# A change to a kernel

A Trainium2 kernel in raw Bass. Each change is traced through the code before it is run; then its result is given, and at the end why.

## The kernel

This version passes the check below. Parts that the changes do not touch are left out, as marked.

~~~python
import concourse.bass as bass
from concourse import mybir
from contextlib import ExitStack
import math
import numpy as np
F32 = mybir.dt.float32
BF16 = mybir.dt.bfloat16
U8 = mybir.dt.uint8
ALU = mybir.AluOpType
ACT = mybir.ActivationFunctionType
AX = mybir.AxisListType.X
AXY = mybir.AxisListType.XY
B, T, D, S = 2, 512, 128, 77
NT = B * T
P = 128
TT = T // P
NTT = NT // P
# ... lines 18 to 36 left out
    def sem(self, name, lane=0):
        return self.sems[self.place[name][0], lane], 1
    def at(self, name, lane=0, round=0):
        engine, i = self.place[name]
        return self.sems[engine, lane], round * self.size[engine] + (i + 1 + self.lead * self.size[engine])
# ... lines 42 to 44 left out
class Core:
    def __init__(self, nc, ctx, dram, layout):
        def sb(name, shape, dt=F32):
            return ctx.enter_context(nc.sbuf_tensor(name, shape, dt))
        self.nc, self.dram, self.layout = nc, dram, layout
        self.x = sb("x_res", [P, B, T])
        self.xn = sb("x_norm", [P, B, T])
        self.y = sb("y", [P, B, T])
        self.cond = sb("condT", [P, B])
        self.ctxT = sb("ctxT", [P, B, S])
# ... lines 55 to 60 stand in the diff
        self.rstd = sb("rstd", [P, B, T])
        self.ps = ctx.enter_context(nc.psum_tensor("ps", [P, 8, 512], F32))
        self.signals = []
    def semaphore(self, name):
        self.signals.append(self.nc.alloc_semaphore(name))
        return self.signals[-1]
    def release(self):
        self.nc.clear_and_free_semaphores(self.signals)
        self.nc.all_engine_barrier()
        self.signals = []
    def weights(self, ctx, pack):
        rows = self.layout[pack]
        whole = ctx.enter_context(self.nc.sbuf_tensor("w_" + pack, [P, sum(n for _, _, n in rows)], F32))
        parts, at = {}, 0
        for name, p, n in rows:
            parts[name] = whole[0:p, at:at + n]
# ... lines 77 to 83 stand in the diff
        k.nc.tensor.matmul(k.ps[:, banks[c], 0:width], k.mean_w[:], src(c), start=True, stop=True)\
            .then_inc(*st.sem(name + ".mean", c))
    for c in range(lanes):
        pe.wait_ge(*st.at(name + ".sq", c, rnd))
        k.nc.tensor.matmul(k.ps[:, banks[c], 0:width], k.mean_w[:], k.sq[:, c, 0:width], start=True, stop=True)\
            .then_inc(*st.sem(name + ".var", c))
def ln_act(k, act, st, name, width, banks, lanes, rnd=0):
    for c in range(lanes):
        act.wait_ge(*st.at(name + ".cent", c, rnd))
        k.nc.scalar.activation(k.sq[:, c, 0:width], k.cent[:, c, 0:width], ACT.Square)\
            .then_inc(*st.sem(name + ".sq", c))
    k.nc.scalar.preload_act_table_set("natural_log_exp_and_others")
    for c in range(lanes):
        act.wait_ge(*st.at(name + ".var", c, rnd))
        k.nc.scalar.activation(k.rstd[:, c, 0:width], k.ps[:, banks[c], 0:width], ACT.Ln, bias=k.eps[:, 0:1])\
            .then_inc(*st.sem(name + ".ln", c))
        act.wait_ge(*st.at(name + ".ln", c, rnd))
        k.nc.scalar.activation(k.rstd[:, c, 0:width], k.rstd[:, c, 0:width], ACT.Exp, scale=-0.5)\
            .then_inc(*st.sem(name + ".rstd", c))
def ln_dve(k, dve, st, name, src, dst, width, banks, lanes, rnd=0, affine=None):
# ... lines 104 to 107 left out
    for c in range(lanes):
# ... lines 109 to 111 left out
        if affine is not None:
            gain, shift = affine(c)
# ... lines 114 to 116 left out
def setup_stage(k):
    nc = k.nc
    with ExitStack() as ctx:
        made = k.semaphore("constants_made")
        landed = k.semaphore("inputs_landed")
        block = ctx.enter_context(nc.Block())
        @block.sync
        def _(sp):
            sp.dma_start(k.x[:], k.dram["x"]).then_inc(landed, 16)
            sp.dma_start(k.ctxT[:], k.dram["ctx"]).then_inc(landed, 16)
            sp.dma_start(k.cond[:], k.dram["cond"]).then_inc(landed, 16)
            sp.wait_ge(landed, 16 * 3)
        @block.gpsimd
        def _(pool):
            nc.gpsimd.memset(k.ident[:], 0.0).then_inc(made, 1)
            nc.gpsimd.memset(k.mean_w[:], 1.0 / D).then_inc(made, 1)
            nc.gpsimd.memset(k.ones[:], 1.0).then_inc(made, 1)
            nc.gpsimd.memset(k.eps[:], LN_EPS).then_inc(made, 1)
            pool.wait_ge(made, 4)
# ... lines 136 to 141 stand in the diff
        block = ctx.enter_context(k.nc.Block())
        @block.sync
        def _(sp):
            sp.dma_start(whole[:], k.dram[pack]).then_inc(landed, 16)
            if experts is not None:
                experts.load(sp)
            sp.wait_ge(landed, 16)
# ... lines 149 to 152 left out
        block = ctx.enter_context(nc.Block())
        @block.sync
        def _(sp):
            sp.dma_start(out, k.x[:]).then_inc(stored, 16)
            sp.wait_ge(stored, 16)
def slots_stage(k, w):
    nc, ps = k.nc, k.ps
    ROUNDS = 3
    SCALE = math.sqrt(D)
# ... lines 162 to 315 stand in the diff
                                        b.unsqueeze(2).broadcast_to([P, n, B]), ALU.add).then_inc(*ga.sem("bias"))
                dve.wait_ge(*ga.at("bias"))
                nc.vector.tensor_scalar(gains[:, 0:n:2], gains[:, 0:n:2], 1.0, None, ALU.add).then_inc(*ga.sem("one"))
                dve.wait_ge(*ga.at("one"))
            for c in range(B):
                dve.wait_ge(*st.at("x.norm", c))
PICK = "{0}.max {0}.eq {0}.rank {0}.first {0}.pick"
class Experts:
    def __init__(self, k, ctx, label, dram):
        self.cuts = dram.shape[0]
        self.w = ctx.enter_context(k.nc.sbuf_tensor(label + "_experts", [P, self.cuts, 3 * P], F32))
        self.dram = dram.rearrange("i p n -> p i n")
        self.parts = [(0, 1), (1, 4), (4, self.cuts)]
        self.landed = [k.semaphore(f"{label}_experts_landed{i}") for i in range(len(self.parts))]
# ... lines 330 to 334 left out
def moe_stage(k, label, kind, E, I, n_shared, experts, w):
    nc, ps = k.nc, k.ps
    N = E + n_shared
# ... lines 338 to 340 left out
    with ExitStack() as ctx:
        def sb(name, shape, dt=F32):
            return ctx.enter_context(nc.sbuf_tensor(f"{label}_{name}", shape, dt))
        logit, sel, eq, pick1, pick2 = (sb(n, [P, NTT, E]) for n in ("logit", "sel", "eq", "pick1", "pick2"))
        gate, rest = sb("gate", [P, NTT, N]), sb("rest", [P, NTT, N])
        top1, top2, first, tot = (sb(n, [P, NTT]) for n in ("top1", "top2", "first", "tot"))
# ... lines 347 to 351 left out
        identb = sb("identb", [P, P], BF16)
# ... lines 353 to 365 left out
        st = Steps(k, label, 1, pe=" ".join(f"g{u} u{u}" for u in range(NU)), act=" ".join(f"t{u}" for u in range(NU)))
# ... lines 367 to 375 left out
        block = ctx.enter_context(nc.Block())
# ... lines 377 to 449 left out
        def _(pool):
            G = nc.gpsimd
# ... lines 452 to 525 left out
                step("w2", V.tensor_tensor(top2[:], first[:], top1[:], ALU.mult))
# ... lines 527 to 538 left out
            step("p0", V.tensor_copy(parts[:, :, 0], gate[:]))
# ... lines 540 to 549 left out
def gru_stage(k, w):
    nc, ps = k.nc, k.ps
    with ExitStack() as ctx:
        def sb(name, shape, dt=F32):
            return ctx.enter_context(nc.sbuf_tensor("g_" + name, shape, dt))
# ... lines 555 to 557 left out
        identb = sb("identb", [P, P], BF16)
# ... lines 559 to 570 left out
        with ExitStack() as pctx:
            pre = Steps(k, "gpre", 2, pe="encp c0 c1 c2 g0 g1 g2", dve="encp_s c0_s c1_s c2_s gx0 gx1 gx2 vrep", pool="h0")
# ... lines 573 to 595 left out
            def _(pool):
                nc.gpsimd.tensor_copy(h[0][:], k.cond[:]).then_inc(*pre.sem("h0"))
                pool.wait_ge(*pre.at("h0"))
# ... lines 599 to 633 left out
        G = [ps[:, 3 * c + 2, 0:3 * P].rearrange("p (g n) -> p g n", n=P) for c in range(B)]
        st = Steps(k, "g", 2, pe="att score gates", act="tanh exp tzr cand",
                   dve="top sinv r z hm zr in h", pool="z1 omz zh saved")
        with nc.Block() as block:
# ... lines 638 to 673 left out
            def _(act):
                A = nc.scalar.activation
# ... lines 676 to 699 left out
            def _(dve):
                V = nc.vector
                def weigh(name, g, c):
                    V.scalar_tensor_tensor(out=used[:, c, g], in0=encg[:, g, c], scalar=1.0, in1=e[:, c], op0=ALU.mult, op1=ALU.mult,
                                           accum_out=mac[:, c, g:g + 1]).then_inc(*st.sem(name, c))
# ... lines 705 to 707 left out
                def top(c, t):
                    dve.wait_ge(*st.at("score", c, t))
                    V.tensor_reduce(ntop[:, c:c + 1], score[c], AX, ALU.max, negate=True).then_inc(*st.sem("top", c))
# ... lines 711 to 759 left out
def shared_attention(k, label, src, w):
    nc, ps = k.nc, k.ps
    SCALE = 1.0 / math.sqrt(DK4)
    PAIRS4 = H4 // 2
    with ExitStack() as ctx:
        def sb(name, shape, dt=F32):
            return ctx.enter_context(nc.sbuf_tensor(f"{label}_{name}", shape, dt))
        q, key = sb("q", [P, B, T]), sb("k", [P, B, T])
        v = sb("v", [P, B, TT, DK4])
        ncol, nb, row = sb("ncol", [P, B, TT, H4]), sb("nb", [P, B, TT, H4, DK4], BF16), sb("row", [P, B, T], BF16)
        identb, onesb = sb("identb", [P, P], BF16), sb("onesb", [P, P], BF16)
        ex = sb("ex", [P, TT, PAIRS4, 2, T])
        inv, o = sb("inv", [P, B, T]), sb("o", [P, B, T])
# ... lines 773 to 784 left out
        st = Steps(k, label, 1, pe="q0 k0 v0 q1 k1 v1 " + pe_steps,
                   act="qc0 qc1 " + names(names(f"e{c}.{t}.{p}" for t, p in two) + f" ln{c} inv{c}" for c in range(B)),
                   dve="kc0 vc0 kc1 vc1 " + names(f"m0.{t}.{p}" for t, p in two) + " hi0 lo0 rc0 " +
                       names(f"m1.{t}.{p}" + (f" ad0.{t}.{p}" if t else "") for t, p in two) + " hi1 lo1 rc1 o0 res0 " +
                       names(f"ad1.{t}.{p}" for t, p in two if t) + " o1 res1")
# ... lines 790 to 804 left out
        block = ctx.enter_context(nc.Block())
# ... lines 806 to 808 left out
        def _(pool):
            nc.gpsimd.memset(nb[:], 0.0).then_inc(filled, 1)
            nc.gpsimd.memset(onesb[:], 1.0).then_inc(filled, 1)
            nc.gpsimd.tensor_copy(identb[:], k.ident[:]).then_inc(filled, 1)
            pool.wait_ge(filled, 3)
# ... lines 814 to 817 left out
                M(ps[:, 2 * c], w["wq"], src[:, c], start=True, stop=True).then_inc(*st.sem(f"q{c}"))
                M(ps[:, 2 * c + 1], w["wk"], src[:, c], start=True, stop=True).then_inc(*st.sem(f"k{c}"))
# ... lines 820 to 880 left out
        def _(act):
            A = nc.scalar.activation
# ... lines 883 to 944 left out
        block = ctx.enter_context(nc.Block())
        @block.vector
        def _(dve):
            nc.vector.tensor_tensor(dst[:], dst[:], src[:], ALU.add).then_inc(added, 1)
            dve.wait_ge(added, 1)
def transformer2_stage(k, w):
    nc, ps = k.nc, k.ps
    SCALE = 1.0 / math.sqrt(DH2)
# ... lines 953 to 970 left out
        def sb(name, shape, dt=F32):
            return ctx.enter_context(nc.sbuf_tensor("t2_" + name, shape, dt))
# ... lines 973 to 975 left out
        center, identb = sb("center", [P, P]), sb("identb", [P, P], BF16)
# ... lines 977 to 986 left out
        inv = sb("inv", [P, T])
# ... lines 988 to 999 left out
        order.sort(key=lambda item: item[0])
# ... lines 1001 to 1007 left out
        st = Steps(k, "t2", 1, pe=lane_steps("pe"), act=lane_steps("act"), dve=lane_steps("dve"))
# ... lines 1009 to 1041 left out
        block = ctx.enter_context(nc.Block())
        @block.sync
        def _(sp):
            attn1, attn2 = (k.dram[name].rearrange("g p n -> p g n") for name in ("attn1", "attn2"))
            sp.dma_start(W["s"][:, 0:1], attn1[:, 0:1]).then_inc(landed[0], 16)
            sp.dma_start(W["s"][:, 1:], attn1[:, 1:]).then_inc(landed[1], 16)
            sp.dma_start(W["x"][:], attn2).then_inc(landed[2], 16)
            for i in range(3):
                sp.wait_ge(landed[i], 16)
# ... lines 1051 to 1213 left out
                    V.tensor_tensor(hn[:, u], ps[:, place["mean", of, u, 0]], k.rstd[:, u], ALU.mult).then_inc(*signal("norm", of, u))
# ... lines 1215 to 1238 left out
                    V.tensor_copy(nb[of][:, r, :, 0:2], ncol[of][:, r]).then_inc(*signal("hi", of, u))
                    dve.wait_ge(*done("hi", of, u))
                    V.tensor_tensor(nb[of][:, r, :, 2:4], ncol[of][:, r], nb[of][:, r, :, 0:2], ALU.subtract).then_inc(*signal("lo", of, u))
# ... lines 1242 to 1283 left out
        def sb(name, shape, dt=F32):
            return ctx.enter_context(k.nc.sbuf_tensor("t6_" + name, shape, dt))
# ... lines 1286 to 1289 left out
        self.center, self.identb = sb("center", [P, P]), sb("identb", [P, P], BF16)
def ternary_stage(k, w, stacks):
    nc, ps = k.nc, k.ps
# ... lines 1293 to 1298 left out
        def sb(name, shape, dt=F32):
            return ctx.enter_context(nc.sbuf_tensor("t5_" + name, shape, dt))
        absw, wq = sb("absw", [P, HID5]), sb("wq", [P, G, HID5])
        asum, scale, inv = sb("asum", [P, G]), sb("scale", [P, G]), sb("inv", [P, G])
# ... lines 1303 to 1311 left out
        ln = Steps(k, "t5n", 2, pe=LN_PE.format("x"), act=LN_ACT.format("x"), dve=LN_DVE.format("x"))
        st = Steps(k, "t5", 2, pe="v b h0 h1 h2 h3 out", act="relu0 relu1 relu2 relu3",
                   dve="vs bs sq0 sq1 sq2 sq3 res")
        norms_in, masks_in, masks_made, rows_in = (k.semaphore("t6_" + n) for n in ("norms_in", "masks_in", "masks_made", "rows_in"))
        zeroed, consts = k.semaphore("t6_zeroed"), k.semaphore("t6_consts")
        block = ctx.enter_context(nc.Block())
# ... lines 1318 to 1352 left out
        def _(act):
            for g, (_, _, a, n) in enumerate(groups):
                if g:
                    act.wait_ge(*prep.at(f"abs{g - 1}"))
                nc.scalar.activation(absw[:, 0:n], a, ACT.Abs, accum_out=asum[:, g:g + 1]).then_inc(*prep.sem(f"abs{g}"))
            ln_act(k, act, ln, "x", T, (0, 4), 2)
            for j in range(NB):
                for c in range(B):
                    act.wait_ge(*st.at(f"h{j}", c))
                    nc.scalar.activation(h[:, c, j], ps[:, 3 * c + j % 2], ACT.Relu).then_inc(*st.sem(f"relu{j}", c))
# ... lines 1363 to 1382 left out
            V.tensor_scalar(scale[:, 0:NB], asum[:, 0:NB], 1.0 / D, None, ALU.mult).then_inc(*prep.sem("mean"))
# ... lines 1384 to 1386 left out
            V.tensor_scalar(scale[:], scale[:], 1e-5, None, ALU.max).then_inc(*prep.sem("scale"))
            dve.wait_ge(*prep.at("scale"))
            V.reciprocal(inv[:], scale[:]).then_inc(*prep.sem("inv"))
# ... lines 1390 to 1415 left out
            V.tensor_scalar(stacks.gains[:, 0:NG:2], stacks.gains[:, 0:NG:2], 1.0, None, ALU.add).then_inc(*prep.sem("one"))
# ... lines 1417 to 1440 left out
                    M(ps[0:RANK5, 3 * c + 2], w["vT"], k.xn[:, c], start=True, stop=True).then_inc(*st.sem("v", c))
# ... lines 1442 to 1469 left out
def transformer3_stage(k, w, stacks):
    nc, ps = k.nc, k.ps
    SCALE = 1.0 / math.sqrt(DH3)
# ... lines 1473 to 1588 left out
    with ExitStack() as ctx:
        def sb(name, shape, dt=F32):
            return ctx.enter_context(nc.sbuf_tensor("t6_" + name, shape, dt))
        gains, qst, kst, kxt, va, vx, center, identb = (stacks.gains, stacks.qst, stacks.kst, stacks.kxt, stacks.va, stacks.vx,
# ... lines 1593 to 1608 left out
        hid = sb("hid", [P, NB, T])
        W, KT, VT, NKV = {"s": wa, "x": wx}, {"s": kst, "x": kxt}, {"s": va, "x": vx}, {"s": T, "x": S}
# ... lines 1611 to 1618 left out
        order.sort(key=lambda item: item[0])
# ... lines 1620 to 1633 left out
        st = Steps(k, "t6", 2, pe=lane_steps("pe"), act=lane_steps("act"), dve=lane_steps("dve"), pool=lane_steps("pool"))
# ... lines 1635 to 1675 left out
        block = ctx.enter_context(nc.Block())
        def stack(sp, dst, parts, which, landed):
            for j in range(3):
                src = parts if which == "q" else parts[:, j:j + 1].broadcast_to([DH3, 3, parts.shape[2]])
# ... lines 1680 to 1683 left out
        def _(sp):
# ... lines 1685 to 1689 left out
            for what, pf, c, l, n in program("sp"):
# ... lines 1691 to 1697 left out
                elif what == "kt":
                    src = part[:, c, 1] if pf == "s" else partx[:, c]
# ... lines 1700 to 1734 left out
        def _(pe):
            M = nc.tensor.matmul
            for item in program("pe"):
# ... lines 1738 to 1746 left out
                    M(ps[:, at], center[:], k.y[:, c], start=True, stop=True).then_inc(*st.sem(pf + "mean", c))
                elif what == "var":
                    pe.wait_ge(*st.at(pf + "sq", c, l))
                    M(ps[:, at], k.mean_w[:], k.sq[:, c], start=True, stop=True).then_inc(*st.sem(pf + "var", c))
                elif what == "kp":
# ... lines 1752 to 1754 left out
                    src = hn[:, c] if pf == "s" else k.ctxT[:, c]
# ... lines 1756 to 1760 left out
                elif what == "vp":
# ... lines 1762 to 1764 left out
                    src, kw = (hn[:, c], P) if pf == "s" else (k.ctxT[:, c], S)
# ... lines 1766 to 1802 left out
                elif what == "o":
# ... lines 1804 to 1809 left out
                    slots = slot[pf, c, l, 2 * n], slot[pf, c, l, 2 * n + 1]
# ... lines 1811 to 1833 left out
        def _(act):
            A = nc.scalar.activation
# ... lines 1836 to 1840 left out
                    A(k.sq[:, c], ps[:, bank("mean", pf, c, l)], ACT.Square).then_inc(*st.sem(pf + "sq", c))
                elif what == "rstd":
                    act.wait_ge(*st.at(pf + "var", c, l))
                    A(k.rstd[:, c], ps[:, bank("var", pf, c, l)], ACT.Ln, bias=k.eps[:, 0:1]).then_inc(*st.sem(pf + "ln", c))
                    act.wait_ge(*st.at(pf + "ln", c, l))
                    A(k.rstd[:, c], k.rstd[:, c], ACT.Exp, scale=-0.5).then_inc(*st.sem(pf + "rstd", c))
# ... lines 1847 to 1874 left out
        def _(pool):
            for what, pf, c, l, n in program("pool"):
                def step(name, out, a, b, op):
                    nc.gpsimd.tensor_tensor(out, a, b, op).then_inc(*st.sem(pf + name, c))
                    pool.wait_ge(*st.at(pf + name, c, l))
                kr, x1, x2 = rot[pf][:], t1[pf][:], t2[pf][:]
                k1, k2, k3 = (part[:, c, 1, i] if pf == "s" else partx[:, c, i] for i in range(3))
                pool.wait_ge(*st.at(pf + "ka1", c, l))
                step("kr", kr, x1, x2, ALU.add)
                step("k1", k1, x1, x2, ALU.add)
                step("kd", x1, kr, k1, ALU.subtract)
                step("k2", k2, kr, k1, ALU.subtract)
                step("k3", k3, x1, k2, ALU.subtract)
        @block.vector
        def _(dve):
            V = nc.vector
            split = {"s": None, "x": None}
            for what, pf, c, l, n in program("dve"):
# ... lines 1893 to 1895 left out
                    V.tensor_tensor(hn[:, c], ps[:, bank("mean", pf, c, l)], k.rstd[:, c], ALU.mult).then_inc(*st.sem(pf + "norm", c))
                    dve.wait_ge(*st.at(pf + "norm", c, l))
                    V.tensor_scalar(hn[:, c], hn[:, c], gains[:, at, c:c + 1], gains[:, at + 1, c:c + 1], ALU.mult, ALU.add)\
                        .then_inc(*st.sem(pf + "affine", c))
                elif what == "ka":
                    m, src = NKV[pf], bank("kp", pf, c, l, n)
# ... lines 1902 to 1976 left out
def rms_stage(k, label, src, dst, gain, eps):
    nc, ps = k.nc, k.ps
    with ExitStack() as ctx:
        e = ctx.enter_context(nc.sbuf_tensor(label + "_eps", [P, 1], F32))
        st = Steps(k, label, 2, pe="ms", act="sq ln rstd", dve="out", pool="eps")
        block = ctx.enter_context(nc.Block())
        @block.gpsimd
        def _(pool):
            nc.gpsimd.memset(e[:], eps).then_inc(*st.sem("eps"))
        @block.tensor
        def _(pe):
            for c in range(B):
                pe.wait_ge(*st.at("sq", c))
# ... lines 1990 to 1998 stand in the diff
                nc.scalar.activation(k.rstd[:, c], ps[:, 4 * c], ACT.Ln, bias=e[:, 0:1]).then_inc(*st.sem("ln", c))
                act.wait_ge(*st.at("ln", c))
                nc.scalar.activation(k.rstd[:, c], k.rstd[:, c], ACT.Exp, scale=-0.5).then_inc(*st.sem("rstd", c))
        @block.vector
        def _(dve):
            for c in range(B):
                dve.wait_ge(*st.at("rstd", c))
                nc.vector.scalar_tensor_tensor(out=dst[:, c], in0=src[:, c], scalar=gain, in1=k.rstd[:, c],
                                               op0=ALU.mult, op1=ALU.mult).then_inc(*st.sem("out", c))
            for c in range(B):
                dve.wait_ge(*st.at("out", c))
def final_stage(k, w, experts):
    nc = k.nc
    with ExitStack() as ctx:
        hn = ctx.enter_context(nc.sbuf_tensor("t7_h", [P, B, T], F32))
# ... lines 2014 to 2056 left out
            k.release()
        store_stage(k, out)
        k.release()
def col(a):
    return a.reshape(-1, 1)
def tiles(a):
    n = a.shape[0] // P
# ... lines 2064 to 2073 stand in the diff
        return rows(np.arange(n, 0, -1, dtype=np.float32), n)
    packs["p1"] = [("router", np.concatenate([i["L0_ffn_gate_w"], i["L0_ffn_shared_expert_gate_w"]]).T), ("rank", rank(E0))]
    packs["p3"] = [("router", i["L1_ffn_router_w"]), ("rank", rank(E1)), ("bias", rows(i["L1_ffn_expert_bias"], E1))]
    packs["p7"] = [("g1", col(i["L3_ffn_g1"])), ("g2", col(i["L3_ffn_g2"])), ("router", i["L3_ffn_Wr"].T), ("rank", rank(E4)), ("bias", rows(i["L3_ffn_expert_bias"], E4)),
                   ("wq", i["L3_ffn_Wq"].T), ("wk", np.tile(i["L3_ffn_Wkc"].T, (1, H4))), ("wv", i["L3_ffn_Wvc"].T), ("wo", i["L3_ffn_Wo"].T)]
    wi = i["L1_xcond_Wi"]
    packs["p2"] = [("att_h", i["L1_xcond_W_att"][0:D]), ("att_e", i["L1_xcond_W_att"][D:]), ("v", i["L1_xcond_V_att"]),
                   ("wix", wi[0:D]), ("wic", wi[D:]), ("uh", i["L1_xcond_Uh"]), ("bi", i["L1_xcond_b"].reshape(3, D).T)]
    L2 = {n[len("L2_xcond_"):]: a for n, a in i.items() if n.startswith("L2_xcond_")}
    packs["p4"] = [("norm_w", np.concatenate([L2[f"norm{j}_w"] for j in (1, 2, 3)], axis=1)),
                   ("norm_b", np.concatenate([L2[f"norm{j}_b"].reshape(2, D).T for j in (1, 2, 3)], axis=1)),
# ... lines 2085 to 2110 left out
        at = 0
        for _, a in rows:
# ... lines 2113 to 2123 left out
        cut = full.reshape(3, n, P, D)
# ... lines 2125 to 2164 left out
~~~

## The check

Each version is built for the chip and then run in the instruction-level simulator with its race detector on. The run must end, and the outputs must be finite and agree with the reference within bounds. A version can fail by a data race, a semaphore race, a deadlock, NaN or inf, wrong values, a read of memory that it has not written, or a refusal by the build. The simulator fills memory that was never written with NaN and refuses most reads of bytes that still belong to an earlier tile.

## Change 1, to the kernel above

~~~diff
--- before.py
+++ after.py
@@ -55,6 +55,7 @@
         self.mean_w = sb("mean_w", [P, P])
         self.ones = sb("ones", [P, P])
         self.ident = sb("ident", [P, P])
+        self.center = sb("center", [P, P])
         self.eps = sb("eps", [P, 1])
         self.cent = sb("cent", [P, B, T])
         self.sq = sb("sq", [P, B, T])
@@ -77,7 +78,44 @@
             at += n
         return whole, parts
 LN_PE, LN_ACT, LN_DVE = "{0}.mean {0}.var", "{0}.sq {0}.ln {0}.rstd", "{0}.cent {0}.norm"
-LNA_DVE = LN_DVE + " {0}.affine"
+LNC_PE, LNC_DVE = "{0}.cent {0}.var", "{0}.norm"
+def center_pe(k, pe, st, name, src, width, banks, ready, weights=None):
+    for c in range(B):
+        ready(c)
+        k.nc.tensor.matmul(k.ps[:, banks[c][0], 0:width], k.center[:] if weights is None else weights, src(c),
+                           start=True, stop=True).then_inc(*st.sem(name + ".cent", c))
+def variance_pe(k, pe, st, name, width, banks, sq=None, rnd=0):
+    sq = k.sq if sq is None else sq
+    for c in range(B):
+        pe.wait_ge(*st.at(name + ".sq", c, rnd))
+        k.nc.tensor.matmul(k.ps[:, banks[c][1], 0:width], k.mean_w[:], sq[:, c, 0:width], start=True, stop=True)\
+            .then_inc(*st.sem(name + ".var", c))
+def square_act(k, act, st, name, width, banks, sq=None, rnd=0, shift=0.0):
+    sq = k.sq if sq is None else sq
+    for c in range(B):
+        act.wait_ge(*st.at(name + ".cent", c, rnd))
+        k.nc.scalar.activation(sq[:, c, 0:width], k.ps[:, banks[c][0], 0:width], ACT.Square, bias=shift)\
+            .then_inc(*st.sem(name + ".sq", c))
+def rstd_act(k, act, st, name, width, banks, rstd=None, rnd=0):
+    rstd = k.rstd if rstd is None else rstd
+    for c in range(B):
+        act.wait_ge(*st.at(name + ".var", c, rnd))
+        k.nc.scalar.activation(rstd[:, c, 0:width], k.ps[:, banks[c][1], 0:width], ACT.Ln, bias=k.eps[:, 0:1])\
+            .then_inc(*st.sem(name + ".ln", c))
+        act.wait_ge(*st.at(name + ".ln", c, rnd))
+        k.nc.scalar.activation(rstd[:, c, 0:width], rstd[:, c, 0:width], ACT.Exp, scale=-0.5)\
+            .then_inc(*st.sem(name + ".rstd", c))
+def norm_dve(k, dve, st, name, dst, width, banks, rstd=None, rnd=0, shift=None):
+    rstd = k.rstd if rstd is None else rstd
+    for c in range(B):
+        dve.wait_ge(*st.at(name + ".rstd", c, rnd))
+        cent = k.ps[:, banks[c][0], 0:width]
+        if shift is None:
+            op = k.nc.vector.tensor_tensor(dst(c), cent, rstd[:, c, 0:width], ALU.mult)
+        else:
+            op = k.nc.vector.scalar_tensor_tensor(out=dst(c), in0=cent, scalar=shift, in1=rstd[:, c, 0:width],
+                                                  op0=ALU.add, op1=ALU.mult)
+        op.then_inc(*st.sem(name + ".norm", c))
 def ln_pe(k, pe, st, name, src, width, banks, lanes, ready, rnd=0):
     for c in range(lanes):
         ready(c)
@@ -136,6 +174,8 @@
             nc.gpsimd.affine_select(out=k.ident[:], in_=k.ident[:], compare_op=ALU.not_equal, fill=1.0, base=0,
                                     pattern=[[-1, P]], channel_multiplier=1).then_inc(made, 1)
             pool.wait_ge(made, 5)
+            nc.gpsimd.tensor_tensor(k.center[:], k.ident[:], k.mean_w[:], ALU.subtract).then_inc(made, 1)
+            pool.wait_ge(made, 6)
 def load_stage(k, whole, pack, experts=None):
     with ExitStack() as ctx:
         landed = k.semaphore("landed_" + pack)
@@ -162,154 +202,240 @@
     with ExitStack() as ctx:
         def sb(name, shape, dt=F32):
             return ctx.enter_context(nc.sbuf_tensor("s0_" + name, shape, dt))
-        slots, mid, y, q, hid = (sb(n, [P, B, T]) for n in ("slots", "mid", "y", "q", "hid"))
-        cn, kT = sb("cn", [P, B, S]), sb("kT", [P, B, S])
-        v = sb("v", [P, B, D])
+        n, y, mid, slots, hid, upd = (sb(name, [P, B, T]) for name in ("n", "y", "mid", "slots", "hid", "upd"))
+        cn, kT, vT = sb("cn", [P, B, S]), sb("kT", [P, B, S]), sb("vT", [P, B, S])
+        kraw, kk, vw = sb("kraw", [P, B, S]), sb("kk", [P, B, S]), sb("vw", [P, B, D])
+        cs, c3, crow = sb("cs", [P, B]), sb("c3", [P, B, 3], BF16), sb("crow", [P, B, S], BF16)
+        identb, ones3 = sb("identb", [P, P], BF16), sb("ones3", [P, T], BF16)
+        cg, cb = sb("cg", [P, 2, P]), sb("cb", [P, 2])
+        w1g, b1p, gs = sb("w1g", [P, P]), sb("b1p", [P, 1]), sb("gs", [P, 1])
         e, rsum = sb("e", [P, B, T]), sb("rsum", [P, B, T])
         top, ssum = sb("top", [P, B]), sb("ssum", [P, B])
-        sig, base = sb("sig", [P, 1]), sb("base", [P, B])
-        BANK = (0, 4)
+        sig, base, bu2 = sb("sig", [P, 1]), sb("base", [P, B]), sb("bu2", [P, 2])
+        QB, MB, XB, CB = ((1, 3), (5, 7)), ((0, 3), (4, 7)), ((0, 3), (4, 7)), ((2, 1), (6, 5))
+        csq, crstd = k.cent[:, :, 0:S], k.cent[:, :, P:P + S]
+        one = Steps(k, "s0one", 1, pe="cols", act="sig", dve="cb b1p cg0 cg1 w1g gs bu0 bu1 base", pool="ones3 identb")
         pre = Steps(k, "s0pre", 2,
-                    pe="c.mean c.var x.mean x.var key value", act="c.sq c.ln c.rstd x.sq x.ln x.rstd sig",
-                    dve="c.cent c.norm c.affine x.cent x.norm kT v base slots")
+                    pe="x.cent c.cent x.var c.var key val wqk cc vw ct", act="x.sq c.sq x.ln x.rstd c.ln c.rstd",
+                    dve="x.norm c.norm c.affine kT vT kraw kk cs hi rest mid3 rest2 lo vws slots crow xb")
         st = Steps(k, "s0", 2,
-                   pe="q.mean q.var query logit colsum upd wu m.mean m.var w1 w2 p.mean p.var",
-                   act="q.sq q.ln q.rstd e m.sq m.ln m.rstd gelu p.sq p.ln p.rstd",
-                   dve="q.cent q.norm q.affine qT top tops inv attn rsum updn wuo m.cent m.norm m.affine w2o "
-                       "p.cent p.norm p.affine")
+                   pe="q.cent q.var logit colsum upd m.cent m.var w1 w2 p.cent p.var",
+                   act="q.sq q.ln q.rstd e cs.ln cs.inv m.sq m.ln m.rstd gelu p.sq p.ln p.rstd",
+                   dve="q.norm top inv attn updn mid m.norm w2o p.norm slots")
         end = k.semaphore("s0_added")
         block = ctx.enter_context(nc.Block())
+        @block.gpsimd
+        def _(pool):
+            nc.gpsimd.memset(ones3[:], 1.0).then_inc(*one.sem("ones3"))
+            nc.gpsimd.tensor_copy(identb[:], k.ident[:]).then_inc(*one.sem("identb"))
+            pool.wait_ge(*one.at("identb"))
         @block.tensor
         def _(pe):
-            ln_pe(k, pe, pre, "c", lambda c: k.ctxT[:, c], S, (1, 5), 2, lambda c: None)
-            ln_pe(k, pe, pre, "x", lambda c: k.x[:, c], T, BANK, 2, lambda c: None if c else pe.wait_ge(*pre.at("c.rstd", 1)))
-            for c in range(B):
-                pe.wait_ge(*pre.at("c.affine", c))
-                nc.tensor.matmul(ps[:, 2 + 4 * c, 0:S], w["wk"], cn[:, c], start=True, stop=True).then_inc(*pre.sem("key", c))
-                nc.tensor.matmul(ps[0:S, 3 + 4 * c, 0:D], cn[:, c], w["wv"], start=True, stop=False)
-                nc.tensor.matmul(ps[0:S, 3 + 4 * c, 0:D], k.ones[0:1, 0:S], w["bv"], start=False, stop=True)\
-                    .then_inc(*pre.sem("value", c))
+            M = nc.tensor.matmul
+            M(ps[:, 3, 0:1], k.center[:], w["q_mu"], start=True, stop=True)
+            M(ps[:, 3, 1:2], k.center[:], w["lnp_b"], start=True, stop=True)
+            M(ps[:, 3, 2:3], w["w1"], w["lnm_b"], start=True, stop=True).then_inc(*one.sem("cols"))
+            center_pe(k, pe, pre, "x", lambda c: k.x[:, c], T, XB, lambda c: None)
+            center_pe(k, pe, pre, "c", lambda c: k.ctxT[:, c], S, CB, lambda c: None)
+            pe.wait_ge(*one.at("b1p"))
+            variance_pe(k, pe, pre, "x", T, XB)
+            variance_pe(k, pe, pre, "c", S, CB, csq)
+            def first(c):
+                pe.wait_ge(*one.at("cg1"))
+                pe.wait_ge(*pre.at("c.rstd", c))
+                pe.wait_ge(*pre.at("x.norm", c))
             for r in range(ROUNDS):
-                ready = (lambda c: pe.wait_ge(*pre.at("slots", c))) if r == 0 else \
-                    (lambda c: pe.wait_ge(*st.at("p.affine", c, r - 1)))
-                ln_pe(k, pe, st, "q", lambda c: slots[:, c], T, BANK, 2, ready, r)
-                for c in range(B):
-                    pe.wait_ge(*st.at("q.affine", c, r))
-                    nc.tensor.matmul(ps[:, 1 + 4 * c], w["wq"], y[:, c], start=True, stop=True).then_inc(*st.sem("query", c))
-                for c in range(B):
-                    pe.wait_ge(*st.at("qT", c, r))
-                    nc.tensor.matmul(ps[0:S, 2 + 4 * c], kT[:, c], q[:, c], start=True, stop=True).then_inc(*st.sem("logit", c))
+                center_pe(k, pe, st, "q", lambda c: n[:, c], T, QB,
+                          first if r == 0 else (lambda c: pe.wait_ge(*st.at("p.norm", c, r - 1))), cg[:, min(r, 1)])
+                if r == 0:
+                    for c in range(B):
+                        pe.wait_ge(*pre.at("c.affine", c))
+                        M(ps[:, 2 + 4 * c, 0:S], w["wk"], cn[:, c], start=True, stop=True).then_inc(*pre.sem("key", c))
+                    for c in range(B):
+                        pe.wait_ge(*pre.at("kT", c))
+                        M(ps[:, 2 + 4 * c, 0:S], w["wv"], cn[:, c], start=True, stop=True).then_inc(*pre.sem("val", c))
+                    for c in range(B):
+                        pe.wait_ge(*pre.at("vT", c))
+                        M(ps[:, 2 + 4 * c, 0:S], w["wqT"], kT[:, c], start=True, stop=True).then_inc(*pre.sem("wqk", c))
+                variance_pe(k, pe, st, "q", T, QB, rnd=r)
+                if r == 0:
+                    for c in range(B):
+                        pe.wait_ge(*pre.at("kk", c))
+                        M(ps[0:S, 2 + 4 * c, 0:1], kT[:, c], w["bq"], start=True, stop=False)
+                        M(ps[0:S, 2 + 4 * c, 0:1], kraw[:, c], w["lnq_b"], start=False, stop=True).then_inc(*pre.sem("cc", c))
+                    for c in range(B):
+                        pe.wait_ge(*pre.at("cs", c))
+                        M(ps[0:S, 2 + 4 * c, 0:D], vT[:, c], w["wu"], start=True, stop=True).then_inc(*pre.sem("vw", c))
+                    pe.wait_ge(*one.at("identb"))
+                    for c in range(B):
+                        pe.wait_ge(*pre.at("vws", c))
+                        M(ps[0:3, 2 + 4 * c, 0:S], c3[0:S, c], identb[0:S, 0:S], start=True, stop=True).then_inc(*pre.sem("ct", c))
+                    for c in range(B):
+                        pe.wait_ge(*pre.at("crow", c))
+                for c in range(B):
+                    M(ps[0:S, 2 + 4 * c], crow[0:3, c], ones3[0:3], start=True, stop=False)
+                for c in range(B):
+                    pe.wait_ge(*st.at("q.norm", c, r))
+                    M(ps[0:S, 2 + 4 * c], kk[:, c], y[:, c], start=False, stop=True).then_inc(*st.sem("logit", c))
                 for c in range(B):
                     pe.wait_ge(*st.at("attn", c, r))
-                    nc.tensor.matmul(ps[:, 3 + 4 * c], k.ones[0:S, :], e[0:S, c], start=True, stop=True)\
-                        .then_inc(*st.sem("colsum", c))
-                    nc.tensor.matmul(ps[:, 1 + 4 * c], v[0:S, c], e[0:S, c], start=True, stop=True)\
-                        .then_inc(*st.sem("upd", c))
-                for c in range(B):
-                    pe.wait_ge(*st.at("updn", c, r))
-                    nc.tensor.matmul(ps[:, 2 + 4 * c], w["wu"], y[:, c], start=True, stop=True).then_inc(*st.sem("wu", c))
-                ln_pe(k, pe, st, "m", lambda c: mid[:, c], T, BANK, 2, lambda c: pe.wait_ge(*st.at("wuo", c, r)), r)
-                for c in range(B):
-                    pe.wait_ge(*st.at("m.affine", c, r))
-                    nc.tensor.matmul(ps[:, 1 + 4 * c], w["w1"], y[:, c], start=True, stop=True).then_inc(*st.sem("w1", c))
+                    M(ps[:, 3 + 4 * c], k.ones[0:S, :], e[0:S, c], start=True, stop=True).then_inc(*st.sem("colsum", c))
+                    M(ps[:, 1 + 4 * c], vw[0:S, c], e[0:S, c], start=True, stop=True).then_inc(*st.sem("upd", c))
+                center_pe(k, pe, st, "m", lambda c: mid[:, c], T, MB, lambda c: pe.wait_ge(*st.at("mid", c, r)))
+                variance_pe(k, pe, st, "m", T, MB, rnd=r)
+                for c in range(B):
+                    pe.wait_ge(*st.at("m.norm", c, r))
+                    M(ps[:, 1 + 4 * c], w1g[:], y[:, c], start=True, stop=True).then_inc(*st.sem("w1", c))
                 for c in range(B):
                     pe.wait_ge(*st.at("gelu", c, r))
-                    nc.tensor.matmul(ps[:, 2 + 4 * c], w["w2"], hid[:, c], start=True, stop=True).then_inc(*st.sem("w2", c))
-                ln_pe(k, pe, st, "p", lambda c: mid[:, c], T, BANK, 2, lambda c: pe.wait_ge(*st.at("w2o", c, r)), r)
+                    M(ps[:, 2 + 4 * c], w["w2"], hid[:, c], start=True, stop=True).then_inc(*st.sem("w2", c))
+                center_pe(k, pe, st, "p", lambda c: mid[:, c], T, MB, lambda c: pe.wait_ge(*st.at("w2o", c, r)))
+                variance_pe(k, pe, st, "p", T, MB, rnd=r)
         @block.scalar
         def _(act):
-            ln_act(k, act, pre, "c", S, (1, 5), 2)
-            ln_act(k, act, pre, "x", T, BANK, 2)
-            nc.scalar.activation(sig[:], w["q_logsig"], ACT.Exp).then_inc(*pre.sem("sig"))
+            A = nc.scalar.activation
+            nc.scalar.preload_act_table_set("natural_log_exp_and_others")
+            A(sig[:], w["q_logsig"], ACT.Exp).then_inc(*one.sem("sig"))
+            square_act(k, act, pre, "x", T, XB)
+            square_act(k, act, pre, "c", S, CB, csq)
+            rstd_act(k, act, pre, "x", T, XB)
+            rstd_act(k, act, pre, "c", S, CB, crstd)
+            act.wait_ge(*one.at("cb"))
             for r in range(ROUNDS):
-                ln_act(k, act, st, "q", T, BANK, 2, r)
-                for c in range(B):
-                    act.wait_ge(*st.at("tops", c, r))
-                    nc.scalar.activation(e[0:S, c], ps[0:S, 2 + 4 * c], ACT.Exp, bias=top[0:S, c:c + 1], scale=SCALE,
-                                         accum_out=ssum[0:S, c:c + 1]).then_inc(*st.sem("e", c))
-                ln_act(k, act, st, "m", T, BANK, 2, r)
+                square_act(k, act, st, "q", T, QB, rnd=r, shift=cb[:, min(r, 1):min(r, 1) + 1])
+                rstd_act(k, act, st, "q", T, QB, rnd=r)
+                for c in range(B):
+                    act.wait_ge(*st.at("top", c, r))
+                    A(e[0:S, c], ps[0:S, 2 + 4 * c], ACT.Exp, bias=top[0:S, c:c + 1], accum_out=ssum[0:S, c:c + 1])\
+                        .then_inc(*st.sem("e", c))
+                for c in range(B):
+                    act.wait_ge(*st.at("colsum", c, r))
+                    A(rsum[:, c], ps[:, 3 + 4 * c], ACT.Ln).then_inc(*st.sem("cs.ln", c))
+                    act.wait_ge(*st.at("cs.ln", c, r))
+                    A(rsum[:, c], rsum[:, c], ACT.Exp, scale=-1.0).then_inc(*st.sem("cs.inv", c))
+                square_act(k, act, st, "m", T, MB, rnd=r)
+                rstd_act(k, act, st, "m", T, MB, rnd=r)
+                act.wait_ge(*one.at("b1p"))
                 for c in range(B):
                     act.wait_ge(*st.at("w1", c, r))
-                    nc.scalar.activation(hid[:, c], ps[:, 1 + 4 * c], ACT.Gelu, bias=w["b1"]).then_inc(*st.sem("gelu", c))
-                ln_act(k, act, st, "p", T, BANK, 2, r)
+                    A(hid[:, c], ps[:, 1 + 4 * c], ACT.Gelu, bias=b1p[:, 0:1]).then_inc(*st.sem("gelu", c))
+                nc.scalar.preload_act_table_set("natural_log_exp_and_others")
+                square_act(k, act, st, "p", T, MB, rnd=r)
+                rstd_act(k, act, st, "p", T, MB, rnd=r)
         @block.vector
         def _(dve):
-            ln_dve(k, dve, pre, "c", lambda c: k.ctxT[:, c], lambda c: cn[:, c], S, (1, 5), 2,
-                   affine=lambda c: (w["lnkv_g"], w["lnkv_b"]))
-            ln_dve(k, dve, pre, "x", lambda c: k.x[:, c], lambda c: k.xn[:, c], T, BANK, 2)
+            V = nc.vector
+            dve.wait_ge(*one.at("cols"))
+            V.tensor_copy(cb[:], ps[:, 3, 0:2]).then_inc(*one.sem("cb"))
+            V.tensor_tensor(b1p[:], ps[:, 3, 2:3], w["b1"], ALU.add).then_inc(*one.sem("b1p"))
+            dve.wait_ge(*one.at("sig"))
+            V.tensor_scalar(cg[:, 0], k.center[:], sig[:, 0:1], None, ALU.mult).then_inc(*one.sem("cg0"))
+            V.tensor_scalar(cg[:, 1], k.center[:], w["lnp_g"], None, ALU.mult).then_inc(*one.sem("cg1"))
+            V.tensor_scalar(w1g[:], w["w1"], w["lnm_g"], None, ALU.mult).then_inc(*one.sem("w1g"))
+            V.tensor_scalar(gs[:], w["lnq_g"], SCALE, None, ALU.mult).then_inc(*one.sem("gs"))
+            V.tensor_tensor(bu2[:, 0:1], w["q_mu"], w["bu"], ALU.add).then_inc(*one.sem("bu0"))
+            V.tensor_tensor(bu2[:, 1:2], w["lnp_b"], w["bu"], ALU.add).then_inc(*one.sem("bu1"))
+            V.tensor_tensor(base[:], k.cond[:], w["b2"].broadcast_to([P, B]), ALU.add).then_inc(*one.sem("base"))
+            norm_dve(k, dve, pre, "x", lambda c: n[:, c], T, XB)
+            norm_dve(k, dve, pre, "c", lambda c: cn[:, c], S, CB, crstd)
+            for c in range(B):
+                dve.wait_ge(*pre.at("c.norm", c))
+                V.tensor_scalar(cn[:, c], cn[:, c], w["lnkv_g"], w["lnkv_b"], ALU.mult, ALU.add).then_inc(*pre.sem("c.affine", c))
             for c in range(B):
                 dve.wait_ge(*pre.at("key", c))
-                nc.vector.tensor_scalar(kT[:, c], ps[:, 2 + 4 * c, 0:S], w["bk"], None, ALU.add).then_inc(*pre.sem("kT", c))
-                dve.wait_ge(*pre.at("value", c))
-                nc.vector.tensor_copy(v[0:S, c], ps[0:S, 3 + 4 * c, 0:D]).then_inc(*pre.sem("v", c))
-                nc.vector.tensor_tensor(base[:, c:c + 1], w["b2"], k.cond[:, c:c + 1], ALU.add).then_inc(*pre.sem("base", c))
-                if c == 0:
-                    dve.wait_ge(*pre.at("sig"))
-                dve.wait_ge(*pre.at("x.norm", c))
-                nc.vector.tensor_scalar(slots[:, c], k.xn[:, c], sig[:, 0:1], w["q_mu"], ALU.mult, ALU.add)\
-                    .then_inc(*pre.sem("slots", c))
+                V.tensor_scalar(kT[:, c], ps[:, 2 + 4 * c, 0:S], w["bk"], None, ALU.add).then_inc(*pre.sem("kT", c))
+            for c in range(B):
+                dve.wait_ge(*pre.at("val", c))
+                V.tensor_scalar(vT[:, c], ps[:, 2 + 4 * c, 0:S], w["bv"], None, ALU.add).then_inc(*pre.sem("vT", c))
+            dve.wait_ge(*one.at("gs"))
+            for c in range(B):
+                dve.wait_ge(*pre.at("wqk", c))
+                V.tensor_copy(kraw[:, c], ps[:, 2 + 4 * c, 0:S]).then_inc(*pre.sem("kraw", c))
+                V.tensor_scalar(kk[:, c], ps[:, 2 + 4 * c, 0:S], gs[:, 0:1], None, ALU.mult).then_inc(*pre.sem("kk", c))
+            for c in range(B):
+                dve.wait_ge(*pre.at("cc", c))
+                V.tensor_scalar(cs[0:S, c:c + 1], ps[0:S, 2 + 4 * c, 0:1], SCALE, None, ALU.mult).then_inc(*pre.sem("cs", c))
+            for c in range(B):
+                rest = cs[0:S, c:c + 1]
+                dve.wait_ge(*pre.at("cs", c))
+                V.tensor_copy(c3[0:S, c, 0:1], rest).then_inc(*pre.sem("hi", c))
+                dve.wait_ge(*pre.at("hi", c))
+                V.tensor_tensor(rest, rest, c3[0:S, c, 0:1], ALU.subtract).then_inc(*pre.sem("rest", c))
+                dve.wait_ge(*pre.at("rest", c))
+                V.tensor_copy(c3[0:S, c, 1:2], rest).then_inc(*pre.sem("mid3", c))
+                dve.wait_ge(*pre.at("mid3", c))
+                V.tensor_tensor(rest, rest, c3[0:S, c, 1:2], ALU.subtract).then_inc(*pre.sem("rest2", c))
+                dve.wait_ge(*pre.at("rest2", c))
+                V.tensor_copy(c3[0:S, c, 2:3], rest).then_inc(*pre.sem("lo", c))
+            for c in range(B):
+                dve.wait_ge(*pre.at("vw", c))
+                dve.wait_ge(*pre.at("lo", c))
+                V.tensor_copy(vw[0:S, c], ps[0:S, 2 + 4 * c, 0:D]).then_inc(*pre.sem("vws", c))
+            for c in range(B):
+                V.tensor_scalar(slots[:, c], n[:, c], sig[:, 0:1], bu2[:, 0:1], ALU.mult, ALU.add).then_inc(*pre.sem("slots", c))
+            for c in range(B):
+                dve.wait_ge(*pre.at("ct", c))
+                V.tensor_copy(crow[0:3, c], ps[0:3, 2 + 4 * c, 0:S]).then_inc(*pre.sem("crow", c))
             for r in range(ROUNDS):
-                ln_dve(k, dve, st, "q", lambda c: slots[:, c], lambda c: y[:, c], T, BANK, 2, r,
-                       affine=lambda c: (w["lnq_g"], w["lnq_b"]))
-                for c in range(B):
-                    dve.wait_ge(*st.at("query", c, r))
-                    nc.vector.tensor_scalar(q[:, c], ps[:, 1 + 4 * c], w["bq"], None, ALU.add).then_inc(*st.sem("qT", c))
+                norm_dve(k, dve, st, "q", lambda c: y[:, c], T, QB, rnd=r, shift=cb[:, min(r, 1):min(r, 1) + 1])
                 for c in range(B):
                     dve.wait_ge(*st.at("logit", c, r))
-                    nc.vector.tensor_reduce(top[0:S, c:c + 1], ps[0:S, 2 + 4 * c], AX, ALU.max, negate=True)\
-                        .then_inc(*st.sem("top", c))
-                    dve.wait_ge(*st.at("top", c, r))
-                    nc.vector.tensor_scalar(top[0:S, c:c + 1], top[0:S, c:c + 1], SCALE, None, ALU.mult)\
-                        .then_inc(*st.sem("tops", c))
+                    V.tensor_reduce(top[0:S, c:c + 1], ps[0:S, 2 + 4 * c], AX, ALU.max, negate=True).then_inc(*st.sem("top", c))
                 for c in range(B):
                     dve.wait_ge(*st.at("e", c, r))
-                    nc.vector.reciprocal(ssum[0:S, c:c + 1], ssum[0:S, c:c + 1]).then_inc(*st.sem("inv", c))
+                    V.reciprocal(ssum[0:S, c:c + 1], ssum[0:S, c:c + 1]).then_inc(*st.sem("inv", c))
                     dve.wait_ge(*st.at("inv", c, r))
-                    nc.vector.tensor_scalar(e[0:S, c], e[0:S, c], ssum[0:S, c:c + 1], 1e-8, ALU.mult, ALU.add)\
-                        .then_inc(*st.sem("attn", c))
-                for c in range(B):
-                    dve.wait_ge(*st.at("colsum", c, r))
-                    nc.vector.reciprocal(rsum[:, c], ps[:, 3 + 4 * c]).then_inc(*st.sem("rsum", c))
+                    V.tensor_scalar(e[0:S, c], e[0:S, c], ssum[0:S, c:c + 1], 1e-8, ALU.mult, ALU.add).then_inc(*st.sem("attn", c))
+                for c in range(B):
                     dve.wait_ge(*st.at("upd", c, r))
-                    dve.wait_ge(*st.at("rsum", c, r))
-                    nc.vector.tensor_tensor(y[:, c], rsum[:, c], ps[:, 1 + 4 * c], ALU.mult).then_inc(*st.sem("updn", c))
-                for c in range(B):
-                    dve.wait_ge(*st.at("wu", c, r))
-                    nc.vector.scalar_tensor_tensor(out=mid[:, c], in0=ps[:, 2 + 4 * c], scalar=w["bu"], in1=slots[:, c],
-                                                   op0=ALU.add, op1=ALU.add).then_inc(*st.sem("wuo", c))
-                ln_dve(k, dve, st, "m", lambda c: mid[:, c], lambda c: y[:, c], T, BANK, 2, r,
-                       affine=lambda c: (w["lnm_g"], w["lnm_b"]))
+                    dve.wait_ge(*st.at("cs.inv", c, r))
+                    V.tensor_tensor(upd[:, c], rsum[:, c], ps[:, 1 + 4 * c], ALU.mult).then_inc(*st.sem("updn", c))
+                    dve.wait_ge(*(st.at("slots", c, r - 1) if r else pre.at("slots", c)))
+                    dve.wait_ge(*st.at("updn", c, r))
+                    V.tensor_tensor(mid[:, c], upd[:, c], slots[:, c], ALU.add).then_inc(*st.sem("mid", c))
+                norm_dve(k, dve, st, "m", lambda c: y[:, c], T, MB, rnd=r)
                 for c in range(B):
                     dve.wait_ge(*st.at("w2", c, r))
-                    nc.vector.scalar_tensor_tensor(out=mid[:, c], in0=ps[:, 2 + 4 * c], scalar=base[:, c:c + 1],
-                                                   in1=mid[:, c], op0=ALU.add, op1=ALU.add).then_inc(*st.sem("w2o", c))
-                ln_dve(k, dve, st, "p", lambda c: mid[:, c], lambda c: slots[:, c], T, BANK, 2, r,
-                       affine=lambda c: (w["lnp_g"], w["lnp_b"]))
-            for c in range(B):
-                dve.wait_ge(*st.at("p.affine", c, ROUNDS - 1))
-                nc.vector.tensor_tensor(k.x[:, c], k.x[:, c], slots[:, c], ALU.add).then_inc(end, 1)
+                    V.scalar_tensor_tensor(out=mid[:, c], in0=ps[:, 2 + 4 * c], scalar=base[:, c:c + 1], in1=mid[:, c],
+                                           op0=ALU.add, op1=ALU.add).then_inc(*st.sem("w2o", c))
+                if r == ROUNDS - 1:
+                    for c in range(B):
+                        V.tensor_scalar(k.x[:, c], k.x[:, c], w["lnp_b"], None, ALU.add).then_inc(*pre.sem("xb", c))
+                norm_dve(k, dve, st, "p", lambda c: n[:, c], T, MB, rnd=r)
+                for c in range(B):
+                    dve.wait_ge(*st.at("p.norm", c, r))
+                    if r < ROUNDS - 1:
+                        V.tensor_scalar(slots[:, c], n[:, c], w["lnp_g"], bu2[:, 1:2], ALU.mult, ALU.add).then_inc(*st.sem("slots", c))
+                    else:
+                        dve.wait_ge(*pre.at("xb", c))
+                        V.scalar_tensor_tensor(out=k.x[:, c], in0=n[:, c], scalar=w["lnp_g"], in1=k.x[:, c],
+                                               op0=ALU.mult, op1=ALU.add).then_inc(end, 1)
             dve.wait_ge(end, 2)
 def norm_stage(k, label, dst=None, gains=None, w=None, b=None):
     nc, ps = k.nc, k.ps
     dst = k.xn if dst is None else dst
+    BANKS = ((0, 2), (4, 6))
     with ExitStack() as ctx:
-        st = Steps(k, label, 2, pe=LN_PE.format("x"), act=LN_ACT.format("x"), dve=LN_DVE.format("x"))
+        st = Steps(k, label, 2, pe=LNC_PE.format("x"), act=LN_ACT.format("x"), dve=LNC_DVE.format("x"))
         ga = Steps(k, label + "g", 1, pe="emb", dve="bias one")
         n = 0 if gains is None else gains.shape[1]
         block = ctx.enter_context(nc.Block())
         @block.tensor
         def _(pe):
-            ln_pe(k, pe, st, "x", lambda c: k.x[:, c], T, (0, 4), 2, lambda c: None)
+            center_pe(k, pe, st, "x", lambda c: k.x[:, c], T, BANKS, lambda c: None)
+            variance_pe(k, pe, st, "x", T, BANKS)
             for j in range(n):
                 mm = nc.tensor.matmul(ps[:, 1, B * j:B * j + B], w[:, j * D:(j + 1) * D], k.cond[:], start=True, stop=True)
             if n:
                 mm.then_inc(*ga.sem("emb"))
         @block.scalar
         def _(act):
-            ln_act(k, act, st, "x", T, (0, 4), 2)
+            nc.scalar.preload_act_table_set("natural_log_exp_and_others")
+            square_act(k, act, st, "x", T, BANKS)
+            rstd_act(k, act, st, "x", T, BANKS)
         @block.vector
         def _(dve):
-            ln_dve(k, dve, st, "x", lambda c: k.x[:, c], lambda c: dst[:, c], T, (0, 4), 2)
+            norm_dve(k, dve, st, "x", lambda c: dst[:, c], T, BANKS)
             if n:
                 dve.wait_ge(*ga.at("emb"))
                 nc.vector.tensor_tensor(gains[:], ps[:, 1, 0:n * B].rearrange("p (j b) -> p j b", b=B),
@@ -1990,9 +2116,9 @@
                 nc.tensor.matmul(ps[:, 4 * c], k.mean_w[:], k.sq[:, c], start=True, stop=True).then_inc(*st.sem("ms", c))
         @block.scalar
         def _(act):
+            nc.scalar.preload_act_table_set("natural_log_exp_and_others")
             for c in range(B):
                 nc.scalar.activation(k.sq[:, c], src[:, c], ACT.Square).then_inc(*st.sem("sq", c))
-            nc.scalar.preload_act_table_set("natural_log_exp_and_others")
             act.wait_ge(*st.at("eps"))
             for c in range(B):
                 act.wait_ge(*st.at("ms", c))
@@ -2064,10 +2190,9 @@
     return a.reshape(n, P, a.shape[1]).transpose(1, 0, 2).reshape(P, n * a.shape[1])
 def laid_out(i):
     packs = {}
-    packs["p0"] = [(n, i["L0_xcond_" + n]) for n in ("wk", "wv", "wq", "wu", "w1", "w2")] + \
+    packs["p0"] = [(n, i["L0_xcond_" + n]) for n in ("wk", "wv", "wu", "w1", "w2")] + [("wqT", i["L0_xcond_wq"].T)] + \
         [(n, col(i["L0_xcond_" + n])) for n in ("q_mu", "q_logsig", "lnkv_g", "lnkv_b", "lnq_g", "lnq_b", "lnm_g",
-                                                "lnm_b", "lnp_g", "lnp_b", "bk", "bq", "bu", "b1", "b2")] + \
-        [("bv", i["L0_xcond_bv"].reshape(1, D))]
+                                                "lnm_b", "lnp_g", "lnp_b", "bk", "bq", "bv", "bu", "b1", "b2")]
     def rows(a, n):
         return np.broadcast_to(a.reshape(1, n), (P, n))
     def rank(n):
~~~

### Trace

1. Hunks in order.
 - Core gains `center` [P,P].
 - New helpers are `center_pe`, `variance_pe`, `square_act`, `rstd_act` and `norm_dve`. `LNA_DVE` goes, and `LNC_PE` and `LNC_DVE` come.
 - Setup builds `center` on Pool and takes `made` to 6.
 - `slots_stage` is rewritten. It uses all eight banks, the Steps `one`, `pre` and `st`, and new bf16 tiles `c3`, `crow`, `identb` and `ones3`.
 - `norm_stage` moves to banks ((0,2),(4,6)).
 - `rms_stage` moves a table preload.
 - Pack p0 gets `wqT` in place of `wq`, and `bv` becomes a column.

2. Setup. Pool waits `made` 5, which covers four memsets and the select, then writes `center = ident - mean_w` and waits 6. Ident and mean are finished before the read. `center` is symmetric, so as lhsT it subtracts the mean over D.

3. Step names against issue order.
 - `one` dve: cb, b1p, cg0, cg1, w1g, gs, bu0, bu1, base, issued in that order.
 - `pre` pe, per lane: x.cent, c.cent, x.var, c.var, key, val, wqk, cc, vw, ct. This matches.
 - `pre` act: x.sq, c.sq, x.ln, x.rstd, c.ln, c.rstd. This matches.
 - `pre` dve: x.norm through lo, then vws, slots, crow, xb. All 17 match.
 - `st` dve has 10 names. Rounds 0 and 1 emit all ten. Round 2 omits `slots`, and nothing waits for it, since mid in round 2 asks for `st.at("slots", c, 1)` = 20. p.norm in round 2 is 29, reached by 20+9.
 - `st` pe (11 names) and act (13 names) match their loops.

4. Start of PSUM use. The three one-column matmuls write bank 3, columns 0 to 2. Each has start=True, and none accumulates, so clearing bits loses no data. DVE reads them for cb and b1p. PE waits `one.at("b1p")` = 2 before x.var overwrites bank 3. c.cent goes to banks 2 and 6 and c.var to 1 and 5. Apart from the three columns in bank 3, no two live values share a bank.

5. Round 0 q.cent writes banks 1 and 5. Does c.ln still read them? `first(c)` waits c.rstd, x.norm and cg1 (4), so c.var is consumed and cg0, cg1 and n are written. q.var writes banks 3 and 7, and c.rstd's count includes x.ln. ACT reads cb after its wait on cb, and DVE reads it after its wait on gs (6).

6. Bank 2/6 chain: key waits c.affine (c.norm and c.sq have read), val waits kT, wqk waits vT, cc waits kk (kraw comes before it), vw waits cs, ct waits vws, and the constant matmul waits crow. Each overwrite follows its reader. vws also waits lo, so ct sees a complete `c3`. `ones3` and `identb` are covered by Pool count 2.

7. Logit accumulation. `crow` x `ones3` (K=3, bf16) starts bank 2 rows 0:77. kk.T y adds with start=False. Bank 6 is separate, and nothing restarts bank 2 between them. In round 1 the previous tenant of bank 2 is w2, read by w2o, and PE has waited p.norm of round 0 for both lanes. Closed.

8. Rest of a round, lane 0.
 - colsum overwrites bank 3 and upd bank 1 after attn, which follows e, top, logit, q.norm and q.rstd.
 - m.cent takes bank 0 after mid. m.var takes bank 3 after m.sq, and ACT issued cs.ln earlier and waited for it.
 - w1 takes bank 1 after m.norm, and updn has read it. w2 takes bank 2 after gelu.
 - p.cent takes bank 0 after w2o. p.var takes bank 3 after m.ln.
 - The next q.cent takes bank 1 after p.norm, which follows gelu.
 ACT and DVE never read one bank together: q.norm follows q.sq through rstd, and e follows top.

9. SBUF reuse. k.rstd for q is rewritten after q.var, which follows q.sq, q.cent and x.norm of that lane. For m it is rewritten after mid, which follows q.norm. y is rewritten by m.norm after the logit was met by DVE. n is rewritten by p.norm after q.cent of the round was consumed. k.x gets xb in round 2, long after PE read it for x.cent, and the final add waits xb. csq (0:77) and crstd (128:205) of k.cent are disjoint.

10. Algebra.
 - The old q is wq.T y. Logits kT.T wq.T y equal (wq kT).T y. With lhsT = wqT the product is wq kT, and the gain lnq_g*SCALE is per partition. The constant is SCALE*(kT.T bq + kraw.T lnq_b), split into three bf16 parts that keep about fp32 precision. Exp drops scale= and top is already scaled.
 - vw = vT.T wu gives wu.T v.T e, and bv is added per partition on vT.
 - Since upd is multiplied by 1/colsum after wu, and that factor is per column, the orders commute.
 - slots carries bu; the q path uses cg and cb without bu. In round 1, cg[:,1] = center scaled by lnp_g, with cb column 1 = center lnp_b. w1g and b1p fold lnm_g and lnm_b. The final x adds lnp_b and lnp_g*n. All agree.

11. 1/colsum is now exp(-ln). colsum is at least 77*1e-8 = 7.7e-7, so Ln is about -14 and finite. The relative error stays small.

12. Same-engine reads. DVE writes bu0, bu1 and base (counts 7 to 9), but its only wait on its own `one` semaphore is for gs (6). Is `slots` reading bu2 a race? The Trainium skill's Vector engine page says a semaphore or one intervening DVE op removes the stale read, and its PSUM page calls the VectorE queue strict FIFO. After bu0 come x.norm, c.norm and many others, with self-waits such as `dve.wait_ge(*pre.at("c.norm", c))`. Completion of that later op implies the earlier ones are done, if the detector credits in-order completion. It stays a small risk. PE reading w1g (5) is covered: DVE waited gs (6) before issuing m.norm.

13. Deadlock. PE between wqk and cc waits q.sq; ACT reaches it after c.rstd and cb, needing only q.cent, already issued. DVE meanwhile waits cc. PE waits crow, which needs ct, already issued. No cycle.

14. Operands. bf16 goes with bf16 in both new matmul pairs. Every DVE op takes at most one PSUM input, Pool touches SBUF only, and start partitions are 0. Pack p0 keeps rows of 128.

15. `norm_stage`: x.cent/x.var fill banks 0, 2, 4, 6, and emb uses bank 1. DVE reads emb after its wait, and the closing wait is x.norm, the only step. `rms_stage` only moves a preload; Square remains a cheap function in every set. Whether unseen lines use `LNA_DVE` is not shown.

16. SBUF growth is 512 B persistent, plus some KiB in the first stage; the total cannot be formed.

17. Weighing: no certain fault appears. The riskiest access is the slots read of `bu2`, closed by the intervening DVE operations with waits such as `pre.at("c.norm", c)`. The bank 2 chain is closed by `pe.wait_ge(*pre.at("crow", c))`. The forecast is a pass.

Verdict before the run: it passes the check (chance of passing: 82 in 100).

### Result

The version passed the check. It also gave the right result on a Trainium2 chip.

## Why change 1 passed

A near version deadlocked:

~~~text
DeadlockException: Deadlock detected!
simulate(): machine quiescent with 36 timeline(s) still parked — deadlock:
  core 0 I-131: parked on SemWait { wait: SyncWait { sync_type: semaphore, id: 104, ant_name: Some("s0pre_act_1"), wait_mode: sem_ge_imm, wait_value: Some(2), wait_reg: None }, receive_overhead_ns: 29 }
  core 0 I-312: parked on SemWait { wait: SyncWait { sync_type: semaphore, id: 102, ant_name: Some("s0pre_pe_1"), wait_mode: sem_ge_imm, wait_value: Some(3), wait_reg: None }, receive_overhead_ns: 8 }
[cut]
~~~

From that version to this one (the hunks that bear on the fault; 4 others are left out):

~~~diff
--- before.py
+++ after.py
@@ -215,8 +215,8 @@
         QB, MB, XB, CB = ((1, 3), (5, 7)), ((0, 3), (4, 7)), ((0, 3), (4, 7)), ((2, 1), (6, 5))
         csq, crstd = k.cent[:, :, 0:S], k.cent[:, :, P:P + S]
+        one = Steps(k, "s0one", 1, pe="cols", act="sig", dve="cb b1p cg0 cg1 w1g gs bu0 bu1 base", pool="ones3 identb")
         pre = Steps(k, "s0pre", 2,
-                    pe="cols x.cent c.cent x.var c.var key val wqk cc vw ct", act="sig x.sq c.sq x.ln x.rstd c.ln c.rstd",
-                    dve="cb b1p cg0 cg1 w1g gs bu0 bu1 base x.norm c.norm c.affine kT vT kraw kk cs hi rest mid3 rest2 lo vws "
-                        "slots crow xb", pool="ones3 identb")
+                    pe="x.cent c.cent x.var c.var key val wqk cc vw ct", act="x.sq c.sq x.ln x.rstd c.ln c.rstd",
+                    dve="x.norm c.norm c.affine kT vT kraw kk cs hi rest mid3 rest2 lo vws slots crow xb")
         st = Steps(k, "s0", 2,
                    pe="q.cent q.var logit colsum upd m.cent m.var w1 w2 p.cent p.var",
@@ -235,12 +235,12 @@
             M(ps[:, 3, 0:1], k.center[:], w["q_mu"], start=True, stop=True)
             M(ps[:, 3, 1:2], k.center[:], w["lnp_b"], start=True, stop=True)
-            M(ps[:, 3, 2:3], w["w1"], w["lnm_b"], start=True, stop=True).then_inc(*pre.sem("cols"))
+            M(ps[:, 3, 2:3], w["w1"], w["lnm_b"], start=True, stop=True).then_inc(*one.sem("cols"))
             center_pe(k, pe, pre, "x", lambda c: k.x[:, c], T, XB, lambda c: None)
             center_pe(k, pe, pre, "c", lambda c: k.ctxT[:, c], S, CB, lambda c: None)
-            pe.wait_ge(*pre.at("b1p"))
+            pe.wait_ge(*one.at("b1p"))
             variance_pe(k, pe, pre, "x", T, XB)
             variance_pe(k, pe, pre, "c", S, CB, csq)
             def first(c):
-                pe.wait_ge(*pre.at("cg1"))
+                pe.wait_ge(*one.at("cg1"))
                 pe.wait_ge(*pre.at("c.rstd", c))
                 pe.wait_ge(*pre.at("x.norm", c))
@@ -296,10 +296,10 @@
             A = nc.scalar.activation
             nc.scalar.preload_act_table_set("natural_log_exp_and_others")
-            A(sig[:], w["q_logsig"], ACT.Exp).then_inc(*pre.sem("sig"))
+            A(sig[:], w["q_logsig"], ACT.Exp).then_inc(*one.sem("sig"))
             square_act(k, act, pre, "x", T, XB)
             square_act(k, act, pre, "c", S, CB, csq)
             rstd_act(k, act, pre, "x", T, XB)
             rstd_act(k, act, pre, "c", S, CB, crstd)
-            act.wait_ge(*pre.at("cb"))
+            act.wait_ge(*one.at("cb"))
             for r in range(ROUNDS):
                 square_act(k, act, st, "q", T, QB, rnd=r, shift=cb[:, min(r, 1):min(r, 1) + 1])
@@ -326,15 +326,15 @@
         def _(dve):
             V = nc.vector
-            dve.wait_ge(*pre.at("cols"))
-            V.tensor_copy(cb[:], ps[:, 3, 0:2]).then_inc(*pre.sem("cb"))
-            V.tensor_tensor(b1p[:], ps[:, 3, 2:3], w["b1"], ALU.add).then_inc(*pre.sem("b1p"))
-            dve.wait_ge(*pre.at("sig"))
-            V.tensor_scalar(cg[:, 0], k.center[:], sig[:, 0:1], None, ALU.mult).then_inc(*pre.sem("cg0"))
-            V.tensor_scalar(cg[:, 1], k.center[:], w["lnp_g"], None, ALU.mult).then_inc(*pre.sem("cg1"))
-            V.tensor_scalar(w1g[:], w["w1"], w["lnm_g"], None, ALU.mult).then_inc(*pre.sem("w1g"))
-            V.tensor_scalar(gs[:], w["lnq_g"], SCALE, None, ALU.mult).then_inc(*pre.sem("gs"))
-            V.tensor_tensor(bu2[:, 0:1], w["q_mu"], w["bu"], ALU.add).then_inc(*pre.sem("bu0"))
-            V.tensor_tensor(bu2[:, 1:2], w["lnp_b"], w["bu"], ALU.add).then_inc(*pre.sem("bu1"))
-            V.tensor_tensor(base[:], k.cond[:], w["b2"].broadcast_to([P, B]), ALU.add).then_inc(*pre.sem("base"))
+            dve.wait_ge(*one.at("cols"))
+            V.tensor_copy(cb[:], ps[:, 3, 0:2]).then_inc(*one.sem("cb"))
+            V.tensor_tensor(b1p[:], ps[:, 3, 2:3], w["b1"], ALU.add).then_inc(*one.sem("b1p"))
+            dve.wait_ge(*one.at("sig"))
+            V.tensor_scalar(cg[:, 0], k.center[:], sig[:, 0:1], None, ALU.mult).then_inc(*one.sem("cg0"))
+            V.tensor_scalar(cg[:, 1], k.center[:], w["lnp_g"], None, ALU.mult).then_inc(*one.sem("cg1"))
+            V.tensor_scalar(w1g[:], w["w1"], w["lnm_g"], None, ALU.mult).then_inc(*one.sem("w1g"))
+            V.tensor_scalar(gs[:], w["lnq_g"], SCALE, None, ALU.mult).then_inc(*one.sem("gs"))
+            V.tensor_tensor(bu2[:, 0:1], w["q_mu"], w["bu"], ALU.add).then_inc(*one.sem("bu0"))
+            V.tensor_tensor(bu2[:, 1:2], w["lnp_b"], w["bu"], ALU.add).then_inc(*one.sem("bu1"))
+            V.tensor_tensor(base[:], k.cond[:], w["b2"].broadcast_to([P, B]), ALU.add).then_inc(*one.sem("base"))
             norm_dve(k, dve, pre, "x", lambda c: n[:, c], T, XB)
             norm_dve(k, dve, pre, "c", lambda c: cn[:, c], S, CB, crstd)
~~~

The easiest place to break is the arithmetic of the two-lane semaphores in the opening stage. `at` derives a wait value from a name's position, `(i + 1 + self.lead * self.size[engine])`, with no regard to lane. So every name that `pre` lists for an engine up to one waited for on lane 1 must be signalled on lane 1 too. Here the once-only steps sit in `one = Steps(k, "s0one", 1, ...)`, and `pre` lists only steps that every lane increments.

The near version listed `cols` first for PE and `sig` first for ACT in `pre`, yet signalled them through `pre.sem("cols")` and `pre.sem("sig")`, which default to lane 0. On lane 1, `x.cent` and `c.cent` raise `s0pre_pe_1` only to 2, while `c.cent` stands third and ACT waits for 3: I-312. ACT has signalled only `x.sq` on lane 1, so `s0pre_act_1` is 1, while PE waits for 2 before `x.var`: I-131. Each waits for the other. The instruction-to-engine pairing is likely, from names and values. The nine one-lane DVE names would have shifted lane 1 as well.

In the passing version, `x.sq` is 1 and `c.cent` is 2 on lane 1, both reached. The rule comes from the code, and the message agrees.

The trace in hindsight. The forecast was right. Step 3 decided it: it matched the `pre` names to their issue order per lane, with 10 PE, 6 ACT and 17 DVE names, and step 13 found no cycle. Neither said why `one` is separate with a single lane, the point on which the near version fell. Step 12's doubt over `bu2` is settled for the simulator's race detector, and the chip run gave the right result. Step 15's "Square remains a cheap function in every set" was a guess, as the skill's list does not name Square; step 15 also left the use of `LNA_DVE` to unseen lines, and the build settles that. Step 16 could form no total; the build had room.

To carry over. When wait values come from a name's position in a list shared by several lanes, check that every name listed up to one waited for on a lane is signalled on that lane too; a list with one lane keeps steps done once out of that count.
